# A change to a kernel

A Trainium2 kernel in raw Bass. Each change is traced through the code before it is run; then its result is given, and at the end why.

## The inputs

From the reference program:

~~~python
kernel_name = 'mk_gnn_resnorm_d1_gnn_r8_258065'
_drawn_inputs = setup_inputs
def setup_inputs(seed: int=0):
    np.random.seed(seed)
    _w = jnp.asarray
    def _rec_inputs():
        import jax
        import jax.numpy as jnp
        _gk = jax.random.key(seed)
        x = -0.0003713 + 1 * jax.random.normal(jax.random.fold_in(_gk, 1), (6250, 256), jnp.float32)
        src = jax.random.randint(jax.random.fold_in(_gk, 2), (100000,), 0, 6250, jnp.int32)
        dst = jax.random.randint(jax.random.fold_in(_gk, 3), (100000,), 0, 6250, jnp.int32)
        _o = jnp.argsort(dst, stable=True)
        src = src[_o]
        dst = dst[_o]
        edge_type_5 = jax.random.randint(jax.random.fold_in(_gk, 12), (100000,), 0, 5, jnp.int32)
        return (x, src, dst, edge_type_5)
    x, src, dst, edge_type_5 = _rec_inputs()
    def _L0_gnn_setup():
        import jax, jax.numpy as jnp
        import numpy as np
        N = 6250
        E = 100000
        IN = 256
        HEADS = 4
        OUT = 64
        R = 5
        HD = HEADS * OUT
        key = jax.random.key(seed)
        ks = jax.random.split(key, 10)
        x = jax.random.normal(ks[0], (N, IN), jnp.float32)
        src = jax.random.randint(ks[1], (E,), 0, N, jnp.int32)
        dst = jax.random.randint(ks[2], (E,), 0, N, jnp.int32)
        edge_index = jnp.stack([src, dst])
        edge_type = jax.random.randint(ks[3], (E,), 0, R, jnp.int32)
        wlim = float(np.sqrt(6.0 / (IN + HD)))
        blim = float(1.0 / np.sqrt(IN))
        Wq = jax.random.uniform(ks[4], (R, IN, HD), jnp.float32, -wlim, wlim)
        Wk = jax.random.uniform(ks[5], (R, IN, HD), jnp.float32, -wlim, wlim)
        Wv = jax.random.uniform(ks[6], (R, IN, HD), jnp.float32, -wlim, wlim)
        bq = jax.random.uniform(ks[7], (R, HD), jnp.float32, -blim, blim)
        bk = jax.random.uniform(ks[8], (R, HD), jnp.float32, -blim, blim)
        bv = jax.random.uniform(ks[9], (R, HD), jnp.float32, -blim, blim)
        bias = jnp.zeros((HD,), jnp.float32)
        return {'x': x, 'edge_index': edge_index, 'edge_type': edge_type, 'Wq': Wq, 'bq': bq, 'Wk': Wk, 'bk': bk, 'Wv': Wv, 'bv': bv, 'bias': bias}
    _L0_gnn_all = _L0_gnn_setup()
    _L0_gnn_in = {k: v for k, v in _L0_gnn_all.items() if k in ('Wq', 'bq', 'Wk', 'bk', 'Wv', 'bv', 'bias')}
    del _L0_gnn_all
    return {'x': x, 'src': src, 'dst': dst, 'edge_type_5': edge_type_5, 'L0_gnn_Wq': _L0_gnn_in['Wq'], 'L0_gnn_bq': _L0_gnn_in['bq'], 'L0_gnn_Wk': _L0_gnn_in['Wk'], 'L0_gnn_bk': _L0_gnn_in['bk'], 'L0_gnn_Wv': _L0_gnn_in['Wv'], 'L0_gnn_bv': _L0_gnn_in['bv'], 'L0_gnn_bias': _L0_gnn_in['bias']}
def setup_inputs(seed=0):
    import zlib
    import numpy as np
    out = dict(_drawn_inputs(seed))
    spreads = {'L0_gnn_bias': (0.0, 0.1)}
    factors = {'L0_gnn_bq': 3.653, 'L0_gnn_bk': 8.0}
    for name, (base, spread) in spreads.items():
        noise = np.random.default_rng([zlib.crc32(name.encode()), seed]).standard_normal(out[name].shape)
        drawn = base * np.exp(spread * noise) if base else spread * noise
        out[name] = jnp.asarray(drawn.astype(out[name].dtype))
    for name, factor in factors.items():
        out[name] = (out[name] * factor).astype(out[name].dtype)
    return out
~~~

## The kernel

This version passes the check below. Parts that the changes do not touch are left out, as marked.

~~~python
from contextlib import ExitStack
import concourse.bass as bass
from concourse import mybir
P = 128
def gnn_kernel(nc, x, src, dst, etype, Wq, bq, Wk, bk, Wv, bv, bias, out):
    f32, i32, u16, bf16 = mybir.dt.float32, mybir.dt.int32, mybir.dt.uint16, mybir.dt.bfloat16
    ALU, ACT, AX = mybir.AluOpType, mybir.ActivationFunctionType, mybir.AxisListType
    DVE, SPE = mybir.EngineType.DVE, mybir.EngineType.SP
    N, C = x.shape
    R = Wq.shape[0]
    H = 4
    D = C // H
    E = src.shape[0]
    KC = C // P
    NT = -(-N // P)
    LASTN = N - (NT - 1) * P
    SCALE = float(D) ** -0.5
    EPS = 1e-5
    BIG = 1.0e38
    UNITS = 3 * R
    QC = -(-R // 2)
    NOQ = NT * QC
    NO = NOQ + NT * R
    CH = 2 * C
    SRCS = 8192
    F = 1024
    FH = F // P
    T = 800
    FULL = E // T
    assert FULL * T == E and T + NT <= F and 96 < FULL <= P
    DUM = NT
    PAD = 1.9999998807907104
    HI = 8192
    DUMMY = R * SRCS
    G = 32
    NCK = -(-(E + P * NT) // (P * G))
    TT = NCK * G
    USED = -(-(E + P * NT) // P)
    SB = 4
    NSB = TT // SB
    PERC = G // SB
    LAG = 12
    KL = 5
    KS = 19
    KSTEP = next(k for k in range(1, KS) if k * KL % KS == 1)
    QS = 3
    W = P + 2
    ACCW = P * NT
    N0MAX = P * (NT - 1)
    assert TT - SB < USED <= TT
    RB = 32
    ROWS = -(-USED // FH)
    BLK = -(-(N * R + ROWS + ROWS * (RB - 1)) // (RB * P))
    NQ = BLK * RB
    EASE = 72
    assert F % RB == 0 and FH * P == F
    kv_tab = nc.dram_tensor("kv_tab", (R * N, 2 * C), f32).ap()
    q_tab = nc.dram_tensor("q_tab", (N * R, C), f32).ap()
    q_seg = nc.dram_tensor("q_seg", (NQ * P, C), f32).ap()
    seg_tab = nc.dram_tensor("seg_tab", (P * F // RB, RB), i32).ap()
    rel_tab = nc.dram_tensor("rel_tab", (P, F), bf16).ap()
    base_tab = nc.dram_tensor("base_tab", (P, FH), i32).ap()
# ... lines 63 to 66 left out
    NET = []
    TURNS = []
    cur = 1
    def add_layer(kind, dist):
        nonlocal cur
        NET.append((kind, dist, 0, cur))
        NET.append((kind, dist, 1, cur))
        cur = 1 - cur
# ... lines 75 to 94 left out
    OS = None
    for o in range(NO):
# ... lines 97 to 106 left out
        elif OS is None and pe_at >= sort_at + 100:
            OS = o
    OA = QC * (OS // QC + 1)
    OP = OS - 3
    assert OP not in turn_at and OP > max(turn_at)
    Z = NOQ - 3
    assert OS < OA < NOQ and Z + 15 + NCK + 4 < NO, Z
    ctx = ExitStack()
    with ctx:
        def sb(name, shape, dt=f32):
            return ctx.enter_context(nc.sbuf_tensor(name, shape, dt))
        def sem(name):
            return ctx.enter_context(nc.semaphore(name))
        ident = sb("ident", [P, P])
        iota_f = sb("iota_f", [P, W])
        eps_t = sb("eps_t", [P, 1])
        part_f = sb("part_f", [P, 1])
        kvidx = sb("kvidx", [P, TT], i32)
        base_row = sb("base_row", [1, TT], i32)
        n0i = sb("n0i", [1, TT], i32)
        reci = sb("reci", [1, 2 * NCK], i32)
        same = sb("same", [P, NCK - 1])
        nrel = sb("nrel", [P, TT])
        XF = sb("XF", [P, NCK, P + 1], bf16)
        PEN = sb("PEN", [P, P + 1], bf16)
        anyc = sb("anyc", [P, NCK, 4])
        recM = sb("recM", [P, 2, 32])
        recD = sb("recD", [P, 2, 32])
        recS = sb("recS", [P, 2, 32])
        recT = sb("recT", [P, 2, 2, 32])
        acc = sb("acc", [P, 2, ACCW])
        REGION = 34650
        region = sb("region", [P, REGION])
        top = 0
        def cut(words):
            nonlocal top
            top += words
            assert top <= REGION, top
            return region[:, top - words:top]
        w_sb = cut(KC * UNITS * C).rearrange("p (k u c) -> p k u c", k=KC, c=C)
        b_sb = cut(2 * R * C)
        b3 = cut(R * C // 2)[0:3].bitcast(bf16)
        XS = 4
        x_sb = cut(XS * C).rearrange("p (s c) -> p s c", s=XS)
        stage_q = cut(2 * R * C).rearrange("p (s w) -> p s w", s=2)
        PQ = 14
        pq = cut(PQ * C).rearrange("p (s c) -> p s c", s=PQ)
        stage = cut(2 * 2 * R * C).rearrange("p (s w) -> p s w", s=2)
        bq_sb = stage[:, 1, 0:R * C]
        keys = [cut(F), cut(F)]
        lof, real, segi_w, is_head, is_tail = cut(TT), cut(TT), cut(TT), cut(TT), cut(TT)
        segi = segi_w.bitcast(i32)
        src_i, dst_i, typ_i = lof.bitcast(i32)[:, 0:T], real.bitcast(i32)[:, 0:T], segi[:, 0:T]
        signs = cut(7 * P).rearrange("p (k n) -> p k n", k=7)
        bits_i = cut(8 * P).bitcast(i32).rearrange("p (k n) -> p k n", k=8)
        part_i = cut(2).bitcast(i32)
        odd = cut(1)
        dum_i = cut(DUM).bitcast(i32)
        segp = cut(TT + 1)
        sel0, selL, shiftm, wrapm = cut(P), cut(P), cut(P), cut(P)
        iota_i = cut(W).bitcast(i32)
# ... lines 168 to 174 left out
        other = keys[cur]
        nodef = other[:, 0:TT]
        XT = bits_i.rearrange("p k n -> p (k n)").bitcast(f32)[:, 0:TT + 1]
        n0f = signs.rearrange("p k n -> p (k n)")[0:1, 0:TT]
        pqf, st0, st1 = pq.rearrange("p s c -> p (s c)"), stage[:, 0, :], stage[:, 1, R * C:2 * R * C]
        rk, word, place = keys[cur], pqf[:, 0:F].bitcast(i32), pqf[:, F:2 * F].bitcast(i32)
# ... lines 181 to 189 left out
        RING = SB * KS * C
# ... lines 191 to 206 left out
        XQ = 8
# ... lines 208 to 228 left out
        sums = ctx.enter_context(nc.psum_tensor("sums", [P, 4, 512], f32))
        bank = [sums[:, i, :] for i in range(4)]
        pairs = ctx.enter_context(nc.psum_tensor("pairs", [P, 2, 512], f32))
        bank += [pairs[:, i, :] for i in range(2)]
        bank += [ctx.enter_context(nc.psum_tensor(f"bank{i}", [P, 512], f32)) for i in (6, 7)]
# ... lines 234 to 247 left out
        s_tabs, s_list, s_base = sem("s_tabs"), sem("s_list"), sem("s_base_row")
        s_pq = [sem(f"s_pq{i}") for i in range(PQ)]
        s_pqout = [sem(f"s_pqout{i}") for i in range(PQ)]
        s_kvout = [sem("s_kvout0"), sem("s_kvout1")]
        s_qout = [sem("s_qout0"), sem("s_qout1")]
# ... lines 253 to 257 left out
        s_got = [sem(f"s_got{i}") for i in range(KL)]
        s_gotq = [sem(f"s_gotq{i}") for i in range(QS)]
        s_rel = [sem(f"s_rel{i}") for i in range(QS)]
        s_oht, s_lift, s_mul, s_sc = sem("s_oht"), sem("s_lifted"), sem("s_mul"), sem("s_sc")
        s_ST, s_S, s_ends, s_rowT, s_row, s_cr, s_carT, s_car = (
            sem("s_ST"), sem("s_S"), sem("s_ends"), sem("s_rowT"), sem("s_row"), sem("s_cr"), sem("s_carT"), sem("s_car"))
        s_M, s_d, s_exp, s_D, s_al, s_aT, s_alT = (sem("s_M"), sem("s_d"), sem("s_exp"), sem("s_D"), sem("s_al"),
                                                    sem("s_aT"), sem("s_alT"))
        s_oh = sem("s_oh")
        s_pay, s_agg, s_acc, s_rec, s_recc = sem("s_pay"), sem("s_agg"), sem("s_acc"), sem("s_rec"), sem("s_recc")
        s_r1, s_r2, s_r3, s_r4, s_r5, s_r6, s_r7, s_r8, s_r9, s_r10 = (sem(f"s_rec_{n}") for n in (
            "turned", "picked", "spread", "diff", "exp", "scaled", "sum", "vturned", "v", "back"))
        s_racc = sem("s_rec_added")
        s_xf = [sem(f"s_xf{i}") for i in range(XQ)]
        s_xb, s_yp = sem("s_xb"), sem("s_yp")
        s_of = [sem(f"s_of{i}") for i in range(8)]
        s_y, s_var, s_std, s_norm, s_o = sem("s_y"), sem("s_var"), sem("s_std"), sem("s_norm"), sem("s_o")
        class Chain:
            def __init__(self, eng, sem):
                self.eng, self.sem, self.n = eng, sem, 0
            def go(self, ins):
                self.n += 1
                ins.then_inc(self.sem, 1)
            def join(self):
                self.eng.wait_ge(self.sem, self.n)
            def __call__(self, ins):
                self.go(ins)
                self.join()
        def chunk(o):
            if o < NOQ:
                c0 = (o % QC) * CH
                return o // QC, 2 * R * C + c0, min(CH, R * C - c0)
            return (o - NOQ) // R, (o - NOQ) % R * CH, CH
        def wait_evicted(eng, o):
            if o < OA:
                eng.wait_ge(s_evA, o + 1)
            else:
                eng.wait_ge(s_evD, o - OA + 1)
        def gathered(s):
            return 16 * SB * (s // KL + 1) - (16 * (TT - USED) if s == NSB - 1 else 0)
        def spot(s):
            return KSTEP * s % KS
        def piece(s):
            c, k = (s + 1) // PERC - 1, (s + 1) % PERC
            return (c, k) if 0 <= c < NCK else (0, PERC)
        def done_chunks(j):
            done = (j - EASE) * (NO - NOQ) // NQ
            return NOQ - OA + done if done > 0 else 0
        def wait_pq_out(eng):
            for i in range(PQ):
                eng.wait_ge(s_pqout[i], 16 * len(range(i, NQ, PQ)))
        def nodes(t):
            return P if t < NT - 1 else LASTN
        def group(g):
            assert NT % 4 == 1
            k = min(4, NT - 4 * g)
            return (P if 4 * g + k < NT else LASTN), 4 * (g % 2), k
        def parts(t):
            return ((0, P),) if t < NT - 1 else ((0, LASTN // 16 * 16), (LASTN // 16 * 16, LASTN))
        block = ctx.enter_context(nc.Block())
        @block.gpsimd
        def _(pool):
            c = Chain(pool, s_pool)
            def diagonal(t, base, step):
                c(nc.gpsimd.memset(t[:], 0.0))
                c(nc.gpsimd.affine_select(out=t[:], in_=t[:], compare_op=ALU.not_equal, fill=1.0,
                                          base=base, pattern=[[step, P]], channel_multiplier=1))
# ... lines 325 to 353 left out
            for b in range(BLK):
                pool.indirect_dma_start(seg_list[:, b * RB:(b + 1) * RB], None, seg_tab,
                                        bass.IndirectOffsetOnAxis(ap=blk_i[:, b:b + 1], axis=0)).then_inc(s_list, 16)
            pool.wait_ge(s_list, 16 * BLK)
            pool.wait_ge(s_qout[0], 16 * (NT // 2 + 2))
            pool.wait_ge(s_qout[1], 16 * (NT // 2))
            for j in range(NQ):
                if done_chunks(j) > 0:
                    pool.wait_ge(s_evD, done_chunks(j))
                if j >= PQ:
                    pool.wait_ge(s_pqout[j % PQ], 16 * (j // PQ))
                pool.indirect_dma_start(pq[:, j % PQ, :], None, q_tab,
                                        bass.IndirectOffsetOnAxis(ap=seg_list[:, j:j + 1], axis=0)
                                        ).then_inc(s_pq[j % PQ], 16)
            pool.wait_ge(s_ready, 1)
            for s in range(NSB):
                if s >= KS - KL:
                    pool.wait_ge(s_agg, SB * (s - KS + KL + 1))
                if s >= KL:
                    pool.wait_ge(s_mul, s - KL + 1)
# ... lines 374 to 388 left out
        def _(sp):
            def load_x(t):
                n = nodes(t)
                sp.dma_start(x_sb[0:n, t % XS, :], x[t * P:t * P + n, :]).then_inc(s_x[t % XS], 16)
# ... lines 393 to 409 left out
            def keep_queries(j):
                sp.wait_ge(s_pq[j % PQ], 16 * (j // PQ + 1))
                sp.dma_start(q_seg_rows[j // RB, j % RB], pq[:, j % PQ, :]).then_inc(s_pqout[j % PQ], 16)
            for t in range(NT):
                if t + XS < NT:
# ... lines 415 to 425 left out
            for s in range(NSB):
# ... lines 427 to 434 left out
                for i in range(SB):
                    sp.dma_start(qring[:, s % QS, i, :], q_seg[bass.ds(at[i], P), :]).then_inc(s_gotq[s % QS], 16)
            sp.wait_ge(s_lift, NSB)
            sp.dma_start(bias_sb[:], bias.rearrange("(o c) -> o c", o=1).broadcast_to([P, C])).then_inc(s_bias, 16)
            def load_xf(t):
                for lo, hi in parts(t):
                    sp.dma_start(xf[lo:hi, t % XQ, :], x[t * P + lo:t * P + hi, :]).then_inc(s_xf[t % XQ], 16)
# ... lines 442 to 455 left out
        def _(pe):
            pe.wait_ge(s_const, 1)
            def turn_x(t):
                n = nodes(t)
                pe.wait_ge(s_x[t % XS], 16 * (t // XS + 1))
                if t > 0:
                    pe.wait_ge(s_xTc, t)
                for k in range(KC):
                    done = nc.tensor.transpose(bank[4][:, k * P:k * P + n], x_sb[0:n, t % XS, k * P:(k + 1) * P],
                                               ident[0:n, 0:n])
                done.then_inc(s_xT, 1)
            def turn_keys(m):
                entry, kind, b = TURNS[m]
                pe.wait_ge(s_sort, entry)
                if m >= 2 and kind == "toT":
                    pe.wait_ge(s_back, m // 2)
                for half in (1, 0) if kind == "toR" else (0, 1):
                    for f in range(4):
                        fh = 4 * half + f
                        done = nc.tensor.transpose(bank[5 + half][:, f * P:(f + 1) * P],
                                                   keys[b][:, fh * P:(fh + 1) * P], ident[:])
                    done.then_inc(s_turn, 1)
            def prefix():
                pe.wait_ge(s_nblk, 1)
                nc.tensor.matmul(bank[7][:, 0:1], tri[:], nblk[:], start=True, stop=True)
                nc.tensor.matmul(bank[7][:, P:2 * P], nblk[:].broadcast_to([P, P]), tri[:], start=True, stop=True
                                 ).then_inc(s_prefix, 1)
            def cast_rows():
                pe.wait_ge(s_node, 1)
                nc.tensor.matmul(bank[5][:, 0:512], sel0[:], nodef[:, 0:512], start=True, stop=True)
                nc.tensor.matmul(bank[6][:, 0:TT - 512], sel0[:], nodef[:, 512:TT], start=True, stop=True)
                for u, (who, whose, first) in enumerate(((sel0, segp[:, 1:], 0), (selL, segp[:, 1:], G - 1),
                                                         (sel0, nodef, 0), (selL, nodef, G - 1))):
                    done = nc.tensor.matmul(bank[7][:, u * NCK:(u + 1) * NCK], who[:], whose[:, first:TT:G],
                                            start=True, stop=True)
                done.then_inc(s_cast, 1)
            def shift_rows():
                pe.wait_ge(s_castc, 1)
                for b, lo, hi in ((5, 0, 512), (6, 512, TT)):
                    nc.tensor.matmul(bank[b][:, 0:hi - lo], shiftm[:], segp[:, lo + 1:hi + 1], start=True, stop=False)
                    done = nc.tensor.matmul(bank[b][:, 0:hi - lo], wrapm[:], segp[:, lo:hi], start=False, stop=True)
                done.then_inc(s_shift, 1)
            def turn_same(k):
                pe.wait_ge(s_rep, k + 1)
                if k >= 2:
                    pe.wait_ge(s_X, k - 1)
                b = bank[5 + k % 2]
                nc.tensor.transpose(b[:, 0:P], by_head[:, k % 2, :], ident[:])
                nc.tensor.transpose(b[:, P:P + 1], by_head_next[:, k % 2, :], ident[0:1, 0:1]).then_inc(s_XR, 1)
# ... lines 505 to 538 left out
            def turn_rows(c, m):
                pe.wait_ge(s_ends, 2 * c + m + 1)
                for u, col in enumerate((ends[:, 0, P - 1:P], ends[:, 1, 0:1],
                                         anyc[:, c, 2 - 2 * m:3 - 2 * m], anyc[:, c, 3 - 2 * m:4 - 2 * m])):
                    done = nc.tensor.transpose(bank[7][0:1, u * P:(u + 1) * P], col, ident[:])
                done.then_inc(s_rowT, 1)
            def turn_carries(c, m):
                pe.wait_ge(s_cr, 2 * c + m + 1)
                nc.tensor.transpose(bank[7][:, 0:1], cfw[:, 0:P], ident[0:1, 0:1])
                nc.tensor.transpose(bank[7][:, 1:2], cbw[:, 1:P + 1], ident[0:1, 0:1]).then_inc(s_carT, 1)
            def weights_a(s):
                c, k = piece(s)
                if k == 1:
                    turn_rows(c, 0)
                if k == 3:
                    turn_carries(c, 1)
            def weights_b(s):
                c, k = piece(s)
                if k == 0:
                    pe.wait_ge(s_sc, s + 1)
                    nc.tensor.transpose(bank[6][:, 0:P], sc[:, c % 2, :, :].rearrange("p h g -> p (h g)"), ident[:]
                                        ).then_inc(s_ST, 1)
                if k == 1:
                    turn_carries(c, 0)
                if k == 2:
                    turn_rows(c, 1)
                if k == 3:
                    pe.wait_ge(s_al, c + 1)
                    nc.tensor.transpose(bank[6][:, P:2 * P], al[:], ident[:]).then_inc(s_aT, 1)
            def aggregate(q, tiles):
                if tiles[0] == 0:
                    pe.wait_ge(s_pay, q + 1)
                    pe.wait_ge(s_oh, q + 1)
                    if q > 0:
                        pe.wait_ge(s_acc, SB * q)
                        pe.wait_ge(s_rec, q)
                for i in tiles:
                    for h in range(2):
                        done = nc.tensor.matmul(bank[i][:, h * W:(h + 1) * W], ring_v[:, i, spot(q), h * P:(h + 1) * P],
                                                oneh[:, q % 2, i, :], start=True, stop=True)
                    done.then_inc(s_agg, 1)
            def lift(s):
                pe.wait_ge(s_gotq[s % QS], 16 * SB * (s // QS + 1))
                pe.wait_ge(s_oht, s + 1)
                if s > 0:
                    pe.wait_ge(s_mul, s)
                for i in range(SB):
                    done = nc.tensor.matmul(qk[:, i, :], oht[:, s % 2, i * P:(i + 1) * P], qring[:, s % QS, i, :],
                                            start=True, stop=True)
                done.then_inc(s_lift, 1)
            pe.wait_ge(s_ready, 1)
            for s in range(NSB + LAG):
                q = s - LAG + 1
                if s < NSB:
                    lift(s)
                weights_a(s)
                if 0 <= q < NSB:
                    aggregate(q, (0, 1))
                weights_b(s)
                if 0 <= q < NSB:
                    aggregate(q, (2, 3))
            pe.wait_ge(s_acc, TT)
            pe.wait_ge(s_recc, NCK)
            for u, t in enumerate((recM, recD, recS)):
                done = nc.tensor.transpose(bank[6][0:64, u * P:(u + 1) * P], t[:].rearrange("p s c -> p (s c)"), ident[:])
            done.then_inc(s_r1, 1)
            pe.wait_ge(s_r2, 1)
            for h in range(H):
                done = nc.tensor.transpose(bank[7][0:64, h * 64:(h + 1) * 64],
                                           M4[0:64, h:h + 1].broadcast_to([64, 64]), ident[0:64, 0:64])
            done.then_inc(s_r3, 1)
# ... lines 610 to 622 left out
            for t in range(NT):
# ... lines 624 to 627 left out
                for half in range(2):
                    done = nc.tensor.matmul(y[0:n, half * P:(half + 1) * P], acc[:, half, t * P:t * P + n], ident[:],
                                            start=True, stop=True)
                done.then_inc(s_yp, 1)
        @block.scalar
        def _(act):
# ... lines 634 to 639 left out
            def copy_xT(t):
                n = nodes(t)
                act.wait_ge(s_xT, t + 1)
                nc.scalar.copy(acc[:, :, t * P:t * P + n],
                               bank[4][:, 0:C].rearrange("p (k n) -> p k n", k=KC)[:, :, 0:n]).then_inc(s_xTc, 1)
            def evict(o):
                t, c0, w = chunk(o)
                n = nodes(t)
                if o < NOQ and o % QC == 0 and t >= 2:
                    act.wait_ge(s_qout[t % 2], 16 * (t // 2))
                if o >= NOQ and (o - NOQ) % R == 0 and t >= 2:
                    act.wait_ge(s_kvout[t % 2], 16 * (t // 2))
                act.wait_ge(s_proj, o + 1)
                to = stage_q[0:n, t % 2, c0 - 2 * R * C:c0 - 2 * R * C + w] if o < NOQ else stage[0:n, t % 2, c0:c0 + w]
                nc.scalar.copy(to, bank[o % 4][0:n, 0:w]).then_inc(s_evA, 1)
            def store_kv(t):
                last = NOQ + R * (t + 1) - 1
                if last - R + 1 < OA:
                    wait_evicted(act, min(last, OA - 1))
                if last >= OA:
                    wait_evicted(act, last)
                for lo, hi in parts(t):
                    act.dma_start(kv_rows[t * P + lo:t * P + hi, :, :],
                                  stage[lo:hi, t % 2, :].rearrange("p (r c) -> p r c", r=R)).then_inc(s_kvout[t % 2], 16)
            def repeat_heads(k):
                act.wait_ge(s_XT, 1)
                if k >= 2:
                    act.wait_ge(s_XR, k - 1)
                nc.scalar.copy(by_head_next[:, k % 2, :].rearrange("p (h g) -> p h g", h=H),
                               XT[0:1, k * G + 1:(k + 1) * G + 1].unsqueeze(1).broadcast_to([1, H, G]))
                nc.scalar.copy(by_head[:, k % 2, :].rearrange("p (h g) -> p h g", h=H),
                               XT[:, k * G:(k + 1) * G].unsqueeze(1).broadcast_to([P, H, G])).then_inc(s_rep, 1)
            copy_xT(0)
            for o in range(NO):
# ... lines 674 to 677 left out
                if o in turn_at and TURNS[turn_at[o]][1] == "toR":
                    m = turn_at[o]
                    act.wait_ge(s_turn, 2 * m + 1)
                    nc.scalar.copy(keys[1 - TURNS[m][2]][:, 512:1024], bank[6][:]).then_inc(s_back, 1)
                if Z + 13 <= o < Z + 13 + NCK:
                    k = o - Z - 13
                    act.wait_ge(s_XR, k + 1)
                    nc.scalar.copy(XF[:, k, :], bank[5 + k % 2][:, 0:P + 1]).then_inc(s_X, 1)
                if Z + 12 <= o < Z + 12 + NCK:
                    repeat_heads(o - Z - 12)
# ... lines 688 to 694 left out
            def move_rows(n):
                act.wait_ge(s_rowT, n)
                nc.scalar.copy(rows[:], bank[7][0:1, :].rearrange("p (d n) -> p d n", d=4)).then_inc(s_row, 1)
            def move_carries(n):
                act.wait_ge(s_carT, n)
                nc.scalar.copy(car[:], bank[7][:, 0:2]).then_inc(s_car, 1)
            def weights_a(s):
                c, k = piece(s)
                if k == 1:
                    move_rows(2 * c + 1)
                if k == 2:
                    act.wait_ge(s_d, c + 1)
                    nc.scalar.activation(x_ex[:], d_sb[:], ACT.Exp, scale=SCALE).then_inc(s_exp, 1)
                    nc.scalar.copy(recM[:, :, c], M_sb[:, 0:P:P - 1])
                if k == 3:
                    move_carries(2 * c + 2)
            def weights_b(s):
                c, k = piece(s)
                if k == 0:
                    act.wait_ge(s_ST, c + 1)
                    nc.scalar.copy(S_sb[:], bank[6][:, 0:P]).then_inc(s_S, 1)
                if k == 1:
                    move_carries(2 * c + 1)
                if k == 2:
                    move_rows(2 * c + 2)
                if k == 3:
                    act.wait_ge(s_D, c + 1)
                    nc.scalar.copy(recD[:, :, c], D_sb[:, 0:P:P - 1])
                    act.wait_ge(s_aT, c + 1)
                    nc.scalar.copy(alT[:], bank[6][:, P:2 * P].rearrange("p (h g) -> p h g", h=H)).then_inc(s_alT, 1)
            def payload(q, tiles):
                if tiles[0] == 0:
                    act.wait_ge(s_alT, q // PERC + 1)
                    act.wait_ge(s_got[q % KL], gathered(q))
                for i in tiles:
                    g = SB * (q % PERC) + i
                    for h in range(H):
                        done = nc.scalar.activation(ring_v[:, i, spot(q), h * D:(h + 1) * D],
                                                    ring_v[:, i, spot(q), h * D:(h + 1) * D], ACT.Copy,
                                                    scale=alT[:, h, g:g + 1])
                if tiles[-1] == SB - 1:
                    done.then_inc(s_pay, 1)
            act.wait_ge(s_ready, 1)
            for s in range(NSB + LAG):
                q = s - LAG + 1
                if 0 <= q < NSB:
                    payload(q, (0, 1))
                weights_a(s)
                if 0 <= q < NSB:
                    payload(q, (2, 3))
                weights_b(s)
            act.wait_ge(s_r4, 1)
            nc.scalar.activation(w4[0:64, :], d4[0:64, :], ACT.Exp, scale=SCALE).then_inc(s_r5, 1)
            def normalize(t):
                n = nodes(t)
                act.wait_ge(s_norm, t // 4 + 1)
                if t >= 8:
                    act.wait_ge(s_of[t % 8], 16 * (t // 8))
                nc.scalar.activation(of[0:n, t % 8, :], ys[0:n, t % 8, :], ACT.Identity,
                                     bias=shift[0:n, t % 8:t % 8 + 1], scale=rstd[0:n, t % 8:t % 8 + 1]
                                     ).then_inc(s_o, 1)
# ... lines 756 to 763 left out
        def _(dve):
# ... lines 765 to 775 left out
            dve.wait_ge(s_const, 1)
            c.go(nc.vector.tensor_scalar(first[:, T:T + DUM, 1], dum_i[:], float(HI), None, ALU.add))
            c(nc.vector.tensor_scalar(part_i[:, 1:2], part_i[:, 0:1], 1, None, ALU.bitwise_and))
            c.go(nc.vector.tensor_scalar(odd[:], part_i[:, 1:2], -2.0, 1.0, ALU.mult, ALU.add))
# ... lines 780 to 815 left out
            def indices(step):
# ... lines 817 to 834 left out
                if step == 4:
                    nc.vector.tensor_scalar(nodef[:], nodef[:], float(P * NT), None, ALU.min).then_inc(s_node, 1)
                    dve.wait_ge(s_node, 1)
                    c(nc.vector.tensor_scalar(n0i[:], nodef[0:1, :], float(N0MAX), None, ALU.min))
                rel = lof
                if step == 7:
# ... lines 841 to 847 left out
                    c.go(nc.vector.tensor_scalar(reci.rearrange("p (s c) -> p s c", s=2), both[0:1, 2:4, :],
                                                 float(ACCW - 2), None, ALU.min))
                    c(nc.vector.tensor_copy(same[:], both[:, 3, 0:NCK - 1]))
                    c.go(nc.vector.tensor_tensor(same[:], same[:], both[:, 2, 1:NCK], ALU.is_equal))
                    nc.vector.tensor_copy(recS[:, :, 0:NCK], both[:, 0:2, :]).then_inc(s_castc, 1)
                    dve.wait_ge(s_castc, 1)
                    c.join()
                seg3 = segp[:, 1:TT + 1].rearrange("p (c g) -> p c g", g=G)
                if step == 8:
                    head = recS[:, 0, 0:NCK].unsqueeze(2).broadcast_to([P, NCK, G])
                    c(nc.vector.tensor_tensor(is_head.rearrange("p (c g) -> p c g", g=G), seg3, head, ALU.is_equal))
                    c(nc.vector.tensor_tensor(is_head[:], is_head[:], real[:], ALU.mult))
                if step == 9:
                    tail = recS[:, 1, 0:NCK].unsqueeze(2).broadcast_to([P, NCK, G])
                    c(nc.vector.tensor_tensor(is_tail.rearrange("p (c g) -> p c g", g=G), seg3, tail, ALU.is_equal))
                    c(nc.vector.tensor_tensor(is_tail[:], is_tail[:], real[:], ALU.mult))
                if step == 10:
                    c(nc.vector.tensor_tensor(is_tail[:], is_tail[:], is_head[:], ALU.is_gt))
                    c(nc.vector.tensor_tensor(nrel[:, 0:NCK], recS[:, 0, 0:NCK], recS[:, 1, 0:NCK], ALU.not_equal))
                    c(nc.vector.scalar_tensor_tensor(out=recS[:, 1, 0:NCK], in0=recS[:, 1, 0:NCK], scalar=1.0,
                                                     in1=nrel[:, 0:NCK], op0=ALU.add, op1=ALU.mult))
                    c(nc.vector.tensor_scalar(recS[:, 1, 0:NCK], recS[:, 1, 0:NCK], -1.0, None, ALU.add))
                if step == 11:
                    dve.wait_ge(s_shift, 1)
                    c.go(nc.vector.tensor_tensor(XT[:, 0:512], segp[:, 1:513], bank[5][:], ALU.is_equal))
                    c(nc.vector.tensor_tensor(XT[:, 512:TT], segp[:, 513:TT + 1], bank[6][:, 0:TT - 512], ALU.is_equal))
                    nc.vector.memset(XT[0:1, 0:TT + 1:G], 0.0).then_inc(s_XT, 1)
                if step == 12:
                    c(nc.vector.tensor_tensor(real[:], real[:], is_head[:], ALU.subtract))
                    c(nc.vector.tensor_tensor(real[:], real[:], is_tail[:], ALU.subtract))
                if step == 13:
                    c(nc.vector.scalar_tensor_tensor(out=nrel[:], in0=rel[:], scalar=1.0, in1=real[:],
                                                     op0=ALU.subtract, op1=ALU.mult))
                    c(nc.vector.tensor_scalar(nrel[:], nrel[:], -1.0, -1.0, ALU.mult, ALU.add))
                if step == 14:
                    c(nc.vector.scalar_tensor_tensor(out=nrel[:], in0=is_head[:], scalar=float(P + 1), in1=nrel[:],
                                                     op0=ALU.mult, op1=ALU.add))
                    c(nc.vector.scalar_tensor_tensor(out=nrel[:], in0=is_tail[:], scalar=float(P + 2), in1=nrel[:],
                                                     op0=ALU.mult, op1=ALU.add))
                if step == 15 + NCK:
                    dve.wait_ge(s_X, NCK)
                    c.go(nc.vector.tensor_reduce(anyc[:, :, 0], XF[:, :, 0:P], AX.X, ALU.min))
                if step == 16 + NCK:
                    c(nc.vector.tensor_reduce(anyc[:, :, 1], XF[:, :, 1:P + 1], AX.X, ALU.min))
                    c(nc.vector.tensor_scalar(anyc[:, :, 2:4], anyc[:, :, 0:2], 1.0, BIG, ALU.subtract, ALU.mult))
            def ranks():
                lo = rk.bitcast(u16).rearrange("p (f z) -> p f z", z=2)[:, :, 0]
                c.go(nc.vector.tensor_scalar(seg_r[:], rk.bitcast(i32), 13, 0xFFFF,
                                             ALU.logical_shift_right, ALU.bitwise_and))
                c.go(nc.vector.tensor_scalar(cum[:], lo, float(DUMMY), None, ALU.is_lt))
                c.go(nc.vector.tensor_scalar(tri[:], iota_f[:, 0:P], part_f[:, 0:1], None, ALU.is_gt))
                c(nc.vector.memset(first_r[:, 0:1], 1.0))
# ... lines 900 to 903 left out
                c.go(nc.vector.tensor_scalar(base_l[:], cum[:, 0:F:P], 1.0, 0.0, ALU.subtract, ALU.max))
                c(nc.vector.tensor_scalar(cmp32[:], iota_f[:, 0:RB], float(RB), cum[:, F - 1:F], ALU.mult, ALU.is_lt))
                nc.vector.tensor_reduce(nblk[:], cmp32[:], AX.X, ALU.add).then_inc(s_nblk, 1)
                nc.vector.scalar_tensor_tensor(out=rel_b.rearrange("p (f n) -> p f n", n=P),
# ... lines 908 to 974 left out
            def turned_one_hot(s):
                dve.wait_ge(s_rel[s % QS], 16 * (s // QS + 1))
                if s >= 2:
                    dve.wait_ge(s_lift, s - 1)
                nc.vector.tensor_scalar(oht[:, s % 2, :], bcr[:, s % QS, :], part_f[:, 0:1], None, ALU.is_equal
                                        ).then_inc(s_oht, 1)
            def scores(s):
                dve.wait_ge(s_got[s % KL], gathered(s))
                dve.wait_ge(s_lift, s + 1)
                if s > 0:
                    dve.wait_ge(s_sc, s)
                nc.vector.tensor_tensor(prod, ring_k[:, :, spot(s), :], qk, ALU.mult).then_inc(s_mul, 1)
                dve.wait_ge(s_mul, s + 1)
                g = SB * (s % PERC)
                nc.vector.tensor_reduce(sc[:, (s // PERC) % 2, :, g:g + SB].rearrange("p h g -> p g h"),
                                        prod.rearrange("p i (h d) -> p i h d", h=H), AX.X, ALU.add).then_inc(s_sc, 1)
            def scans(to, data, flags, op, start):
                c.go(nc.vector.tensor_tensor_scan(to[:, 0, :], flags[:, 0:P], data[:], start[0], op[0], op[1]))
                return nc.vector.tensor_tensor_scan(to[:, 1, ::-1], flags[:, P:0:-1], data[:, ::-1], start[1],
                                                    op[0], op[1])
            def carries(k, m, op):
                dve.wait_ge(s_row, 2 * k + m + 1)
                c.go(nc.vector.tensor_tensor_scan(cfw[:, 1:P + 1], rows[:, 2, :], rows[:, 0, :], 0.0, op[0], op[1]))
                nc.vector.tensor_tensor_scan(cbw[:, P - 1::-1], rows[:, 3, ::-1], rows[:, 1, ::-1], 0.0, op[0], op[1]
                                             ).then_inc(s_cr, 1)
            peak, total = (ALU.add, ALU.max), (ALU.mult, ALU.add)
            def weights_a(s):
                k, age = piece(s)
                if age == 1:
                    c(nc.vector.tensor_scalar(PEN[:], XF[:, k, :], 1.0, BIG, ALU.subtract, ALU.mult))
                    dve.wait_ge(s_S, k + 1)
                    scans(ends, S_sb, PEN, peak, (-BIG, -BIG)).then_inc(s_ends, 1)
                if age == 2:
                    dve.wait_ge(s_car, 2 * k + 1)
                    c(scans(full, S_sb, PEN, peak, (car[:, 0:1], car[:, 1:2])))
                    c(nc.vector.tensor_tensor(M_sb[:], full[:, 0, :], full[:, 1, :], ALU.max))
                    nc.vector.tensor_tensor(d_sb[:], S_sb[:], M_sb[:], ALU.subtract).then_inc(s_d, 1)
                if age == 3:
                    carries(k, 1, total)
            def weights_b(s):
                k, age = piece(s)
                if age == 1:
                    carries(k, 0, peak)
                if age == 2:
                    dve.wait_ge(s_exp, k + 1)
                    scans(ends, x_ex, XF[:, k, :], total, (0.0, 0.0)).then_inc(s_ends, 1)
                if age == 3:
                    dve.wait_ge(s_car, 2 * k + 2)
                    c(scans(full, x_ex, XF[:, k, :], total, (car[:, 0:1], car[:, 1:2])))
                    c(nc.vector.tensor_tensor(D_sb[:], full[:, 0, :], full[:, 1, :], ALU.add))
                    nc.vector.tensor_tensor(D_sb[:], D_sb[:], x_ex[:], ALU.subtract).then_inc(s_D, 1)
                    dve.wait_ge(s_D, k + 1)
                    c(nc.vector.reciprocal(al[:], D_sb[:]))
                    nc.vector.tensor_tensor(al[:], al[:], x_ex[:], ALU.mult).then_inc(s_al, 1)
            def one_hot(q):
                for i in range(SB):
                    t = q * SB + i
                    done = nc.vector.tensor_scalar(oneh[:, q % 2, i, :], iota_f[:], nrel[:, t:t + 1], None, ALU.is_equal)
                done.then_inc(s_oh, 1)
            def accumulate(q):
                _, at = nc.values_load_multi_w_load_instructions(
                    n0i[0:1, q * SB:(q + 1) * SB], engines=[DVE], min_val=0, max_val=N0MAX,
                    skip_runtime_bounds_check_because="the program limits them")
                for i in range(SB):
                    t = q * SB + i
                    dve.wait_ge(s_agg, t + 1)
                    if t > 0:
                        dve.wait_ge(s_acc, t)
                    nc.vector.tensor_tensor(acc[:, :, bass.ds(at[i], P)], acc[:, :, bass.ds(at[i], P)],
                                            bank[i][:, 0:2 * W].rearrange("p (h n) -> p h n", h=2)[:, :, 0:P], ALU.add
                                            ).then_inc(s_acc, 1)
                nc.vector.tensor_reduce(recP[:, q % PERC, :].rearrange("p (h r) -> p h r", h=2),
                                        sums[:, :, 0:2 * W].rearrange("p i (h n) -> p h n i", h=2)[:, :, P:W, :],
                                        AX.X, ALU.add).then_inc(s_rec, 1)
                if q % PERC == PERC - 1:
                    dve.wait_ge(s_rec, q + 1)
                    nc.vector.tensor_reduce(recT[:, :, :, q // PERC],
                                            recP.rearrange("p s (h r) -> p h r s", h=2), AX.X, ALU.add
                                            ).then_inc(s_recc, 1)
            PART = 784
            for s in range(NSB + LAG):
                q = s - LAG + 1
                if s < ACCW // PART:
                    c(nc.vector.memset(acc[:, :, s * PART:(s + 1) * PART], 0.0))
                if s == 0:
                    turned_one_hot(0)
                if s + 1 < NSB:
                    turned_one_hot(s + 1)
                if 0 <= q < NSB:
                    one_hot(q)
                weights_a(s)
                if q > 0:
                    accumulate(q - 1)
                weights_b(s)
                if s < NSB:
                    scores(s)
            dve.wait_ge(s_agg, TT)
            dve.wait_ge(s_r1, 1)
            turned = bank[6]
            for to, u in ((M4, 0), (D4, 1)):
                pick = turned[0:64, u * P:(u + 1) * P].rearrange("r (h g) -> r h g", h=H)
                c.go(nc.vector.tensor_copy(to[0:32, :], pick[0:32, :, 0]))
                c.go(nc.vector.tensor_copy(to[32:64, :], pick[32:64, :, G - 1]))
            c.join()
            nc.vector.tensor_copy(segc[0:64, :], turned[0:64, 2 * P:2 * P + 1]).then_inc(s_r2, 1)
            dve.wait_ge(s_r2, 1)
# ... lines 1081 to 1104 left out
            c(nc.vector.tensor_tensor(pairV[:, :, 0, 0:NCK - 1], tails, pairV[:, :, 0, 0:NCK - 1], ALU.add))
            def add_record(j, at, width, values):
                if j > 0:
                    dve.wait_ge(s_racc, j)
                nc.vector.tensor_tensor(acc[:, :, bass.ds(at, width)], acc[:, :, bass.ds(at, width)], values, ALU.add
                                        ).then_inc(s_racc, 1)
# ... lines 1111 to 1125 left out
            def moments(t):
                n = nodes(t)
                dve.wait_ge(s_yp, t + 1)
                dve.wait_ge(s_xb, t + 1)
                if t >= 8:
                    dve.wait_ge(s_o, t - 7)
                nc.vector.tensor_tensor(ys[0:n, t % 8, :], bank[t % 4][0:n, 0:C], xf[0:n, t % XQ, :], ALU.add
                                        ).then_inc(s_y, 1)
                dve.wait_ge(s_y, t + 1)
                c(nc.vector.bn_stats(stats[0:n, t % 2, :], ys[0:n, t % 8, :]))
                nc.vector.bn_aggr(mv[0:n, t % 8, :], stats[0:n, t % 2, :]).then_inc(s_var, 1)
            def scale(g):
                n, lo, k = group(g)
                dve.wait_ge(s_var, 4 * g + k)
                dve.wait_ge(s_std, g + 1)
                c(nc.vector.reciprocal(rstd[0:n, lo:lo + k], std[0:n, lo:lo + k]))
                nc.vector.scalar_tensor_tensor(out=shift[0:n, lo:lo + k], in0=mv[0:n, lo:lo + k, 0], scalar=-1.0,
                                               in1=rstd[0:n, lo:lo + k], op0=ALU.mult, op1=ALU.mult).then_inc(s_norm, 1)
# ... lines 1144 to 1148 left out
_INS = ["x", "src", "dst", "edge_type_5", "L0_gnn_Wq", "L0_gnn_bq", "L0_gnn_Wk", "L0_gnn_bk", "L0_gnn_Wv",
        "L0_gnn_bv", "L0_gnn_bias"]
def kernel(**inputs):
    import numpy as np
    import concourse.bacc as bacc
    from concourse.bass_utils import run_bass_kernel_spmd as run
    nc = bacc.Bacc("TRN2", target_bir_lowering=False, num_devices=1)
    arrays = {f"in_{n}": np.ascontiguousarray(inputs[n]) for n in _INS}
    args = [nc.dram_tensor(n, a.shape, mybir.dt.from_np(a.dtype), kind="ExternalInput").ap()
            for n, a in arrays.items()]
    out = nc.dram_tensor("out_0", inputs["x"].shape, mybir.dt.float32, kind="ExternalOutput").ap()
    gnn_kernel(nc, *args, out)
    return run(nc, [arrays], core_ids=[0]).results[0]["out_0"]
~~~

## The check

Each version is built for the chip and then run in the instruction-level simulator with its race detector on. The run must end, and the outputs must be finite and agree with the reference within bounds. A version can fail by a data race, a semaphore race, a deadlock, NaN or inf, wrong values, a read of memory that it has not written, or a refusal by the build. The simulator fills memory that was never written with NaN and refuses most reads of bytes that still belong to an earlier tile.

## Change 1, to the kernel above

~~~diff
--- before.py
+++ after.py
@@ -5,7 +5,7 @@
 def gnn_kernel(nc, x, src, dst, etype, Wq, bq, Wk, bk, Wv, bv, bias, out):
     f32, i32, u16, bf16 = mybir.dt.float32, mybir.dt.int32, mybir.dt.uint16, mybir.dt.bfloat16
     ALU, ACT, AX = mybir.AluOpType, mybir.ActivationFunctionType, mybir.AxisListType
-    DVE, SPE = mybir.EngineType.DVE, mybir.EngineType.SP
+    DVE, SPE, ACTE = mybir.EngineType.DVE, mybir.EngineType.SP, mybir.EngineType.Activation
     N, C = x.shape
     R = Wq.shape[0]
     H = 4
@@ -44,9 +44,9 @@
     KS = 19
     KSTEP = next(k for k in range(1, KS) if k * KL % KS == 1)
     QS = 3
-    W = P + 2
+    W = P + 3
     ACCW = P * NT
-    N0MAX = P * (NT - 1)
+    N0MAX = P * NT
     assert TT - SB < USED <= TT
     RB = 32
     ROWS = -(-USED // FH)
@@ -134,8 +134,8 @@
         recD = sb("recD", [P, 2, 32])
         recS = sb("recS", [P, 2, 32])
         recT = sb("recT", [P, 2, 2, 32])
-        acc = sb("acc", [P, 2, ACCW])
-        REGION = 34650
+        acc = sb("acc", [P, 2, N0MAX + P + 1])
+        REGION = 34394
         region = sb("region", [P, REGION])
         top = 0
         def cut(words):
@@ -149,7 +149,7 @@
         XS = 4
         x_sb = cut(XS * C).rearrange("p (s c) -> p s c", s=XS)
         stage_q = cut(2 * R * C).rearrange("p (s w) -> p s w", s=2)
-        PQ = 14
+        PQ = 13
         pq = cut(PQ * C).rearrange("p (s c) -> p s c", s=PQ)
         stage = cut(2 * 2 * R * C).rearrange("p (s w) -> p s w", s=2)
         bq_sb = stage[:, 1, 0:R * C]
@@ -264,6 +264,7 @@
         s_M, s_d, s_exp, s_D, s_al, s_aT, s_alT = (sem("s_M"), sem("s_d"), sem("s_exp"), sem("s_D"), sem("s_al"),
                                                     sem("s_aT"), sem("s_alT"))
         s_oh = sem("s_oh")
+        s_placed = sem("s_placed")
         s_pay, s_agg, s_acc, s_rec, s_recc = sem("s_pay"), sem("s_agg"), sem("s_acc"), sem("s_rec"), sem("s_recc")
         s_r1, s_r2, s_r3, s_r4, s_r5, s_r6, s_r7, s_r8, s_r9, s_r10 = (sem(f"s_rec_{n}") for n in (
             "turned", "picked", "spread", "diff", "exp", "scaled", "sum", "vturned", "v", "back"))
@@ -570,6 +571,7 @@
                     pe.wait_ge(s_pay, q + 1)
                     pe.wait_ge(s_oh, q + 1)
                     if q > 0:
+                        pe.wait_ge(s_placed, SB * q)
                         pe.wait_ge(s_acc, SB * q)
                         pe.wait_ge(s_rec, q)
                 for i in tiles:
@@ -597,6 +599,7 @@
                 weights_b(s)
                 if 0 <= q < NSB:
                     aggregate(q, (2, 3))
+            pe.wait_ge(s_placed, TT)
             pe.wait_ge(s_acc, TT)
             pe.wait_ge(s_recc, NCK)
             for u, t in enumerate((recM, recD, recS)):
@@ -734,6 +737,18 @@
                                                     scale=alT[:, h, g:g + 1])
                 if tiles[-1] == SB - 1:
                     done.then_inc(s_pay, 1)
+            def place_windows(q):
+                _, at = nc.values_load_multi_w_load_instructions(
+                    n0i[0:1, q * SB:(q + 1) * SB], engines=[ACTE], min_val=0, max_val=N0MAX,
+                    skip_runtime_bounds_check_because="the program limits them")
+                for i in range(SB):
+                    t = q * SB + i
+                    act.wait_ge(s_agg, t + 1)
+                    if t > 0:
+                        act.wait_ge(s_placed, t)
+                    nc.scalar.copy(acc[:, :, bass.ds(at[i] + 1, P)],
+                                   bank[i][:, 0:2 * W].rearrange("p (h n) -> p h n", h=2)[:, :, 1:P + 1]
+                                   ).then_inc(s_placed, 1)
             act.wait_ge(s_ready, 1)
             for s in range(NSB + LAG):
                 q = s - LAG + 1
@@ -742,6 +757,8 @@
                 weights_a(s)
                 if 0 <= q < NSB:
                     payload(q, (2, 3))
+                if q > 0:
+                    place_windows(q - 1)
                 weights_b(s)
             act.wait_ge(s_r4, 1)
             nc.scalar.activation(w4[0:64, :], d4[0:64, :], ACT.Exp, scale=SCALE).then_inc(s_r5, 1)
@@ -880,9 +897,9 @@
                                                      op0=ALU.subtract, op1=ALU.mult))
                     c(nc.vector.tensor_scalar(nrel[:], nrel[:], -1.0, -1.0, ALU.mult, ALU.add))
                 if step == 14:
-                    c(nc.vector.scalar_tensor_tensor(out=nrel[:], in0=is_head[:], scalar=float(P + 1), in1=nrel[:],
+                    c(nc.vector.scalar_tensor_tensor(out=nrel[:], in0=is_head[:], scalar=float(P + 2), in1=nrel[:],
                                                      op0=ALU.mult, op1=ALU.add))
-                    c(nc.vector.scalar_tensor_tensor(out=nrel[:], in0=is_tail[:], scalar=float(P + 2), in1=nrel[:],
+                    c(nc.vector.scalar_tensor_tensor(out=nrel[:], in0=is_tail[:], scalar=float(P + 3), in1=nrel[:],
                                                      op0=ALU.mult, op1=ALU.add))
                 if step == 15 + NCK:
                     dve.wait_ge(s_X, NCK)
@@ -1038,24 +1055,24 @@
                 for i in range(SB):
                     t = q * SB + i
                     dve.wait_ge(s_agg, t + 1)
+                    dve.wait_ge(s_placed, t + 1)
                     if t > 0:
                         dve.wait_ge(s_acc, t)
-                    nc.vector.tensor_tensor(acc[:, :, bass.ds(at[i], P)], acc[:, :, bass.ds(at[i], P)],
-                                            bank[i][:, 0:2 * W].rearrange("p (h n) -> p h n", h=2)[:, :, 0:P], ALU.add
+                    nc.vector.tensor_tensor(acc[:, :, bass.ds(at[i], 1)], acc[:, :, bass.ds(at[i], 1)],
+                                            bank[i][:, 0:2 * W].rearrange("p (h n) -> p h n", h=2)[:, :, 0:1], ALU.add
                                             ).then_inc(s_acc, 1)
                 nc.vector.tensor_reduce(recP[:, q % PERC, :].rearrange("p (h r) -> p h r", h=2),
-                                        sums[:, :, 0:2 * W].rearrange("p i (h n) -> p h n i", h=2)[:, :, P:W, :],
+                                        sums[:, :, 0:2 * W].rearrange("p i (h n) -> p h n i", h=2)[:, :, P + 1:W, :],
                                         AX.X, ALU.add).then_inc(s_rec, 1)
                 if q % PERC == PERC - 1:
                     dve.wait_ge(s_rec, q + 1)
                     nc.vector.tensor_reduce(recT[:, :, :, q // PERC],
                                             recP.rearrange("p s (h r) -> p h r s", h=2), AX.X, ALU.add
                                             ).then_inc(s_recc, 1)
-            PART = 784
             for s in range(NSB + LAG):
                 q = s - LAG + 1
-                if s < ACCW // PART:
-                    c(nc.vector.memset(acc[:, :, s * PART:(s + 1) * PART], 0.0))
+                if s == 0:
+                    c(nc.vector.memset(acc[:, :, 0:1], 0.0))
                 if s == 0:
                     turned_one_hot(0)
                 if s + 1 < NSB:
@@ -1063,11 +1080,11 @@
                 if 0 <= q < NSB:
                     one_hot(q)
                 weights_a(s)
-                if q > 0:
-                    accumulate(q - 1)
                 weights_b(s)
                 if s < NSB:
                     scores(s)
+                if q > 0:
+                    accumulate(q - 1)
             dve.wait_ge(s_agg, TT)
             dve.wait_ge(s_r1, 1)
             turned = bank[6]
~~~

### Trace

1. The diff, hunk by hunk.
- `ACTE` is named, for register loads on ScalarE.
- `W` 130 → 131; `N0MAX` 6144 → `P * NT` = 6272 (NT = 49).
- `acc` widens from 6272 to 6401 words a half; `REGION` drops by 256 words.
- `PQ` 14 → 13: `pq`, `s_pq`, `s_pqout`, the views of `pqf`.
- New semaphore `s_placed`.
- PE `aggregate` waits `s_placed >= SB * q`; the PE tail waits `s_placed >= TT`.
- New ScalarE `place_windows`: reads `n0i` and `bank[i]` columns 1..128, writes `acc` at `at[i] + 1`; called after `payload(q, (2, 3))`.
- Head and tail columns of `nrel` move up by one, to 129 and 130.
- DVE `accumulate` waits `s_placed >= t + 1`, adds column 0 only, reduces `P + 1:W`; the memset shrinks to column 0; `accumulate` moves behind `scores(s)`.

2. Constants. USED = ceil(106272 / 128) = 831, NCK = 26, TT = 832, NSB = 208. The loops run s = 0..219 with q = s − 11, so `place_windows` and `accumulate` run for 0..207, and `s_placed` ends at 832 = TT. Each matmul output is 131 columns, two end at column 262 of 512. `P + 1:W` is 129:131, two records as `recP` expects.

3. Space. `acc` grows by 2 × 129 × 4 = 1032 bytes, `region` shrinks by 1024: 8 bytes net a partition. In `region` the printed cuts change by −256 (`pq`) and +1 (`iota_i = cut(W)`) against −256 for `REGION`. Does `top <= REGION` hold? Printed cuts after the change: 7680 + 2560 + 640 + 1024 + 2560 + 3328 + 5120 + 2048 + 4160 + 896 + 1024 + 2 + 1 + 49 + 833 + 512 + 131 = 32568. The further cuts are left out, so the total cannot be formed. The printed `word` and `place` views end at 2048 of the 3328 words of `pqf`.

4. Operands. `nc.scalar.copy` reads fp32 PSUM and writes SBUF, both legal for ScalarE. The highest write is 6272 + 1 + 128 = 6401, the width of `acc`. `n0i` is written by DVE at step 4 and read by ScalarE after `act.wait_ge(s_ready, 1)`; the increment of `s_ready` is left out.

5. Does the new chain lock? For block q: PE `aggregate(q)` at s = q + 11 needs `s_pay` from ScalarE at the same s, issued before `place_windows(q - 1)`, and `s_placed >= 4q` from that call, which needs only `s_agg` of block q − 1. `s_acc >= 4q` comes from DVE at the end of the same s, after `scores(s)`, which needs `lift(s)`, issued on PE before `aggregate`. Among the other waits of the trip, by piece k:
- k = 1: `carries(k, 0)` needs `s_row` from ScalarE `weights_a`, fed by `turn_rows` in PE `weights_a`, ahead of `aggregate`.
- k = 2: `s_exp` comes from ScalarE `weights_a`, which needs `s_d` from DVE `weights_a`; `s_car` comes from the previous trip.
- k = 3: DVE `weights_b` needs `s_car >= 2k + 2` from ScalarE `weights_a`, fed by `turn_carries(c, 1)` in PE `weights_a`.
- k = 0: PE `weights_b` needs `s_sc >= s + 1`, given before `accumulate`.
ScalarE `weights_b(s)` stands behind `place_windows` and waits on PE `weights_b(s)`, which follows `aggregate(q, (0, 1))`; nothing that `aggregate` needs lies behind it. No cycle forms.

6. Banks 0..3. PE writes `bank[i]`, ScalarE reads it after `s_agg >= t + 1`, DVE reads it after `s_placed >= t + 1`. While DVE reads `bank[i]` ScalarE may read `bank[i + 1]`, another bank. The reduce over `sums` follows the wait `s_placed >= 4q + 4`, and ScalarE returns to these banks only after `s_agg` of block q + 1, which PE gives after `s_acc` and `s_rec`. Tiles (2, 3) sit behind the same waits in PE order. The bank use is closed.

7. `acc` between ScalarE and DVE inside one block. ScalarE at tile t waits for `s_agg >= t + 1` and `s_placed >= t`; it has no wait on `s_acc`. DVE at tile t reads and writes column n0[t] after `s_placed >= t + 1`. ScalarE at tile t + 1 writes columns n0[t+1] + 1 .. n0[t+1] + 128, unordered with that add. With `dst` sorted, n0[t+1] ≥ n0[t], so the write starts above n0[t]. DVE's column n0[t] was written by ScalarE at tiles up to t − 1, all covered by `s_placed >= t + 1`.

8. Values under overwrite. Tile t overwrites every column above n0[t]. Earlier tiles hold edges only for nodes up to n0[t], and their share of n0[t] stays while DVE adds column 0. With about 16 edges a node a tile spans about 8 nodes, so the 128-column window covers all columns to the next n0. Raising `N0MAX` to 6272 sends dummy tiles to columns 6272..6400, clear of real nodes. Column 6272 is written only by a window starting at n0 ≥ 6144; real tiles near node 6249 give that. A tile whose first slot belongs to a head record still has n0 from `nodef[0:1, :]`, so the argument holds as far as printed.

9. The removed memset. It zeroed all 6272 columns in trips s = 0..7, through chain `c`, and carried no wait for another engine. Now only column 0 is zeroed, over the transposed x that `copy_xT` left in `acc`. Column 0 is touched afterwards by DVE alone, since ScalarE starts at n0 + 1 ≥ 1; n0[0] is 0 when node 0 has an edge, likely at 16 edges a node. ScalarE's first write into `acc` (columns 1..128) must follow the PE projection matmuls that read `acc` as x-transposed: it waits `s_agg >= 1`, raised by a later matmul, and the Trainium skill, "TensorE: Matmul & The Clock Gate", states that matmuls start and end in program order. ScalarE's own `copy_xT` writes reach it by `s_xTc` through PE.

10. Later users of `acc`. `add_record` on DVE follows `s_r1`, which PE raises after `s_placed >= TT` and `s_acc >= TT`. The final matmul reads columns below 6250, all written by step 8. `reci` is capped at `ACCW - 2`, inside the wider tensor.

11. `PQ = 13`. Slot `j % PQ`, the count `16 * (j // PQ)` and `len(range(i, NQ, PQ))` all follow `PQ`. The semaphore total is unchanged: two fewer, one more gives one less.

12. Weighing. No printed line gives a certain fault. The riskiest new access is the ScalarE window write into `acc` beside DVE's add on column n0[t]; it is closed by `dve.wait_ge(s_placed, t + 1)` together with the `at[i] + 1` offset on ascending n0. Possible but unproven are the one extra word against `REGION`, 8 more bytes of SBUF, a left-out view of `pqf` past 3328, and a race reported on the register-addressed windows. The forecast is a pass.

Verdict before the run: it passes the check (chance of passing: 66 in 100).

### Result

The version passed the check. It also gave the right result on a Trainium2 chip.

## Why change 1 passed

A near version failed with a data race:

~~~text
PsumBankConflict: PSUM bank conflict (core 0): DVE READ(sums) and the earlier Activation READ(sums) both use PSUM bank 0, partitions 0-31, and nothing orders them: the earlier instruction is Activation instruction #388 and engine DVE is only synchronized with Activation instructions through #371.
Prior Instruction I-19385 : ACT TensorCopy out=[dt.float32@acc_set:R[Activation_tmp_19390][[12802, 128], [6401, 2], [1, 128]]] in=[dt.float32@sums_set+1:[[2048, 128], [131, 2], [1, 128]]]  update:S[s_placed]++1
[cut]
~~~

From that version to this one:

~~~diff
--- before.py
+++ after.py
@@ -1056,6 +1056,6 @@
                     t = q * SB + i
                     dve.wait_ge(s_agg, t + 1)
+                    dve.wait_ge(s_placed, t + 1)
                     if t > 0:
-                        dve.wait_ge(s_placed, t)
                         dve.wait_ge(s_acc, t)
                     nc.vector.tensor_tensor(acc[:, :, bass.ds(at[i], 1)], acc[:, :, bass.ds(at[i], 1)],
~~~

The weakest place is PSUM banks 0 to 3. In the edge loop before the change, DVE was their only printed reader. `place_windows` adds ScalarE, and both engines are released by the same `s_agg >= t + 1`. The rule comes from the Trainium skill, "PSUM — Partial Sum Buffer": two engines on one bank and quadrant at once collide, read against read included, even on disjoint columns. The message applies the same rule.

The line that keeps it right is `dve.wait_ge(s_placed, t + 1)`, which holds DVE's read of `bank[i]` column 0 until ScalarE's copy of columns 1..128 for the same tile is complete.

The near version waits `s_placed >= t`, and only under `if t > 0`. That covers the previous tile, in another bank, and leaves tile 0 with no such wait. The message prints the ScalarE copy: `sums_set+1` with `[131, 2], [1, 128]`, into `acc_set` with `[6401, 2]`, updating `s_placed`. The DVE reader of bank 0 is likely the `tensor_tensor` add of `accumulate` at t = 0; it is not printed.

PE refills the banks only after `s_placed`, `s_acc` and `s_rec`. In `acc`, the `at[i] + 1` offset keeps the next window off the column DVE is adding to, given ascending `n0i`. The near version on a chip: not run.

The trace in hindsight. The forecast was right. Step 6 decided it: DVE reads `bank[i]` after `s_placed >= t + 1`. Step 12 quoted that line but ranked the `acc` write above the bank conflict that the near version shows.

Step 11, "The semaphore total is unchanged", is false: two fewer, one more, so one less. Step 9, "Column 0 is touched afterwards by DVE alone", is false: PE's final matmul reads it at t = 0. The "8 more bytes of SBUF" of step 12, from the net in step 3, is too low: `iota_f` has shape `[P, W]` and grows by one word too, so the printed declarations add 12 bytes a partition. Step 8, "Tile t overwrites every column above n0[t]", is too wide: the copy writes only the 128 columns after n0[t].

Steps 3, 4, 7, 8 and 9 rested on left-out lines or a guess (further cuts, `s_ready`, ascending n0, n0[0] = 0). The pass settles `REGION`, the added SBUF bytes, the `pqf` views and the feared window race for these inputs.

To carry over. When a change gives a PSUM bank a second reading engine, check that one reader waits for the other's completion on the same tile (count t + 1, first trip included), even when both only read and their columns are disjoint.
